# A change to a kernel

A Trainium2 kernel in raw Bass. Each change is traced through the code before it is run; then its result is given, and at the end why.

## The inputs

From the reference program:

~~~python
kernel_name = 'mk_flamingo_gated_d2_seqx_r8_927d6c'
~~~

The reference program's inputs, by name, type and shape:

~~~text
x: float32 [2, 512, 128]
ctx_1024: float32 [2, 154, 128]
g_xattn: float32 [2]
g_ffn: float32 [2]
L0_xattn_Wq: float32 [128, 1024]
L0_xattn_Wk: float32 [128, 1024]
L0_xattn_Wv: float32 [128, 1024]
L0_xattn_Wo: float32 [1024, 128]
L0_xattn_bo: float32 [128]
L0_xattn_q_gamma: float32 [64]
L0_xattn_q_beta: float32 [64]
L0_xattn_k_gamma: float32 [64]
L0_xattn_k_beta: float32 [64]
L0_ffn_w_router: float32 [8, 128]
L0_ffn_w_gate: float32 [256, 128]
L0_ffn_w_down: float32 [8, 128, 256]
L1_xattn_fm_w: float32 [8, 8]
L1_xattn_fm_b: float32 [8]
L1_xattn_fc_w: float32 [128, 256]
L1_xattn_fc_b: float32 [128]
L1_ffn_Wr: float32 [128, 8]
L1_ffn_br: float32 [8]
L1_ffn_W1: float32 [8, 128, 512]
L1_ffn_b1: float32 [8, 512]
L1_ffn_W2: float32 [8, 512, 128]
L1_ffn_b2: float32 [8, 128]
~~~

## The kernel

This version passes the check below. Parts that the changes do not touch are left out, as marked.

~~~python
from contextlib import ExitStack
import numpy as np
import concourse.bass as bass
from concourse import mybir
ALU = mybir.AluOpType
ACT = mybir.ActivationFunctionType
AX = mybir.AxisListType
F32 = mybir.dt.float32
F16 = mybir.dt.float16
BF16 = mybir.dt.bfloat16
U32 = mybir.dt.uint32
P = 128
B, N, D = 2, 512, 128
M = 154
KA, KC, KCP = 128, 26, 32
KW = KA + KCP
TB = N // P
T = B * TB
NH, HD = 16, 64
G = 4
NG = NH // G
GT = B * NG
EPS = 1e-5
# ... lines 24 to 26 left out
FD = 16
NB = (N * B + E1 * (P - 1)) // P
WS = 64.0
ROW = {}
# ... lines 31 to 35 left out
ROWS = _at
def build(nc, x_d, out_d, rows_d, ident_d, tri_d, ctx_d, wq_d, wk_d, wv_d, wo_d, fm_d,
          wgate_d, wdown_d, wrouter_d, fcw_d, wr_d, w1_d, b1_d, w2_d, b2_d):
    with ExitStack() as ctx:
        def sb(name, shape, dt=F32):
            return ctx.enter_context(nc.sbuf_tensor(name, shape, dt))
        def sem(name):
            return ctx.enter_context(nc.semaphore(name))
# ... lines 44 to 60 left out
        def row(name):
            a, b = ROW[name]
            return rows[:, a:b]
# ... lines 64 to 146 left out
        xs_d = nc.dram_tensor("sorted_tokens", (NB * P, D), F32, kind="Internal").ap()
        ys_d = nc.dram_tensor("sorted_outputs", (NB * P, D), F32, kind="Internal").ap()
        ps = ctx.enter_context(nc.psum_tensor("ps", [P, 8, 512], F32))
# ... lines 150 to 171 left out
        s_kd = sem("key_parts_dve")
        s_v1 = sem("value_ones")
        s_m1 = sem("minus_ones")
        s_k1 = sem("key_stacks_transposed")
        s_k1e = sem("key_stacks_out")
# ... lines 177 to 208 left out
        s_pool = sem("pool_chain")
# ... lines 210 to 245 left out
        def per_layer(name):
            return [sem(f"{name}{k}") for k in range(2)]
# ... lines 248 to 275 left out
        JOBS = (("kv", 0), ("kv", 1), ("q", 0), ("q", 1), ("q", 2), ("q", 3), ("kv", 2), ("kv", 3),
                ("q", 4), ("q", 5), ("q", 6), ("q", 7))
        NJ = len(JOBS)
        KTJOB = (3, 4, 5, 6, 9, 10, 11, 12)
        PROJ = []
# ... lines 281 to 287 left out
        def job_of(what, i):
            return JOBS.index(("q" if what == "q" else "kv", i))
        def pair(n):
            b = 2 * (n % 3)
            return ps[:, b:b + 2, :]
        def pair_of(what, i):
            return pair(PROJ.index((what, i)))
        kT1 = kT[:].bitcast(BF16)
        q_stack = (qs.rearrange("p t h a d -> p t h (a d)"), qs1.rearrange("p t h a d -> p t h (a d)"))
        q_T = (qT[:], qT[:].bitcast(BF16))
        ident_q = (ident16, identb)
        QK = (P, 6 * FD)
        SCALE = (1.0, D ** -0.5)
        KPARTS = ((kT[:, 0], kT[:, 1]), (kT1[:, 0],))
        QM = (P - 1, 6 * FD)
        SK = (P, P)
        VW = (HD + 1, 3 * (FD + 1))
        osums = (osum, osum1)
        def pv_parts(k, b, h, c):
            if k == 0:
                v = vc if c else va
                return ((0, v[:, 0, b, h, :]), (0, v[:, 1, b, h, :]), (1, v[:, 0, b, h, :]))
            v = (vc1 if c else va1)[:, b, h].rearrange("p a d -> p (a d)")
            return ((0, v), (1, v[:, 0:2 * V1]))
        def groups():
            return range(-2, GT + 1)
        def where(g, j):
            return G * g + j, g // NG, G * (g % NG) + j
        MROWS = (1, 2)
# ... lines 317 to 335 left out
            def scores(g, j):
                i, b, h = where(g, j)
                if j == 0:
                    pe.wait_ge(s_md[k], 16 * MROWS[k] * (g + 1))
                if i >= 2:
                    pe.wait_ge(s_e[k], i - 1)
                n = len(KPARTS[k])
                for q, kk in enumerate(KPARTS[k]):
                    last = pe.matmul(ps[:, 2 + i % 2, :], kk[0:SK[k], b, h, 0:KA], qTk[0:SK[k], g % 3, j, :],
                                     start=(q == 0), stop=(q == n - 1))
                last.then_inc(s_s2[k], 1)
            def scores_c(g):
                if g:
                    pe.wait_ge(s_ec[k], g)
                n = len(KPARTS[k])
                for q, kk in enumerate(KPARTS[k]):
                    for j in range(G):
                        i, b, h = where(g, j)
                        last = pe.matmul(ps[KCP * j:KCP * j + KCP, 4, :], kk[0:SK[k], b, h, KA:KW],
                                         qTk[0:SK[k], g % 3, j, :], start=(q == 0), stop=(q == n - 1),
                                         tile_position=(0, KCP * j))
                last.then_inc(s_s2c[k], 1)
            def stacks_ready(b):
                if k == 0:
                    pe.wait_ge(s_ql, TB * (b + 1))
                    pe.wait_ge(s_kl, NG * (b + 1))
                else:
                    pe.wait_ge(s_qd, 3 * (b + 1))
                    pe.wait_ge(s_qa, 2 * (b + 1))
                    pe.wait_ge(s_qp, b + 1)
# ... lines 366 to 396 left out
            def maxima_in(g):
                pe.wait_ge(s_ms[k], g + 1)
                if g >= 3:
                    pe.wait_ge(s_pve[k], G * (g - 2))
                for t in range(TB):
                    last = pe.transpose(m_ps[k][:, t * P:t * P + P],
                                        m_1[k][:, g % 2, t, 0:MROWS[k]].rearrange("p a j -> p (a j)"), ident_q[k][:])
                last.then_inc(s_mt[k], 1)
# ... lines 405 to 436 left out
        def queries_out(eng, k, g, half):
            o = ps[:, 5, :].bitcast(BF16 if k else F16)[0:QK[k], :].rearrange("p (u n) -> p u n", u=2)
            dst = q_T[k][0:QK[k], g % 3, 2 * half:2 * half + 2, :]
            eng.wait_ge(s_qt[k], 2 * g + half + 1)
            if half == 0:
                eng.activation(dst, o, ACT.Copy).then_inc(s_qea[k], 1)
            else:
                eng.tensor_copy(dst, o).then_inc(s_qed[k], 1)
        def maxima_to_stacks(sp, k, g):
            sp.wait_ge(s_me[k], g + 1)
            for a in range(MROWS[k]):
                sp.dma_start(q_T[k][QM[k] + a:QM[k] + a + 1, g % 3, :, :],
                             m_T[k][G * a:G * a + G, g % 2, :]).then_inc(s_md[k], 16)
        ORDER = (0, 1, 2, G, 3)
        def e32_free(eng, k, g, j):
            if g:
                eng.wait_ge(s_el[k], (G + 1) * (g - 1) + ORDER.index(j) + 1)
        def attention_act(act, k, beside=None):
            def exps(g, j):
                if k == 0 and g == 0 and j == 0:
                    act.wait_ge(s_kl, GT)
                i = G * g + j
                act.wait_ge(s_s2[k], i + 1)
                e32_free(act, k, g, j)
                act.activation(e32[:, j, :], ps[:, 2 + i % 2, :], ACT.Exp, scale=SCALE[k]).then_inc(s_e[k], 1)
            def exps_c(g):
                act.wait_ge(s_s2c[k], g + 1)
                e32_free(act, k, g, G)
                act.activation(e32[:, G, :], ps[:, 4, :], ACT.Exp, scale=SCALE[k]).then_inc(s_ec[k], 1)
            def values_out(g, j):
                i, b, h = where(g, j)
                act.wait_ge(s_pv[k], i + 1)
                act.activation(osums[k][:, TB * b:TB * b + TB, h, :],
                               ps[:, 6 + i % 2, 0:TB * VW[k]].rearrange("p (t d) -> p t d", t=TB),
                               ACT.Copy).then_inc(s_pve[k], 1)
# ... lines 472 to 512 left out
        def attention_dve(dve, k, link, beside=None):
            def lo(g):
                for n, j in enumerate(ORDER):
                    if n == 0:
                        dve.wait_ge(s_eha[k], g + 1)
                        if g >= 2:
                            dve.wait_ge(s_pv[k], G * (g - 1))
                    else:
                        dve.wait_ge(s_ehp[k], G * g + n)
                    dve.tensor_tensor(el[:, g % 2, j, :], e32[:, j, :], eh[:, g % 2, j, :], ALU.subtract)\
                       .then_inc(s_el[k], 1)
            def maxima(g, heads):
                for j in heads:
                    i = G * g + j
                    for half in range(2):
                        dve.wait_ge(s_s1[k], 2 * i + half + 1)
                        dve.tensor_reduce(mx[:, g % 2, 2 * half:2 * half + 2, j],
                                          ps[:, half, 0:2 * M].rearrange("p (u m) -> p u m", u=2),
                                          AX.X, ALU.max).then_inc(s_mx[k], 1)
            def maxima_split(g):
                dve.wait_ge(s_mx[k], 2 * G * (g + 1))
                if g >= 2:
                    dve.wait_ge(s_mt[k], g - 1)
                hi = m_1[k][:, g % 2, :, 0, :]
                if k == 0:
                    dve.tensor_copy(hi, mx[:, g % 2]).then_inc(s_ms[k], 1)
                else:
                    link(dve.tensor_copy(hi, mx[:, g % 2]))
                    dve.tensor_tensor(m_1[k][:, g % 2, :, 1, :], mx[:, g % 2], hi, ALU.subtract).then_inc(s_ms[k], 1)
# ... lines 542 to 552 left out
        on = qs_flat[:, 8192:12288].bitcast(F32)\
            .rearrange("p (z n) -> p z n", z=2)
        HCH = (NH * HD // P, NH * FD // P)
        oT = qs_flat[:, 12288:16384].rearrange("p (z l n) -> p z l n", z=2, l=2)
        def project_out_pe(pe, k, weights):
            C = HCH[k]
# ... lines 559 to 581 left out
        def project_out_act(act, k):
            C = HCH[k]
            for t in range(T):
                act.wait_ge(s_ot, T * k + t + 1)
                if t >= 2:
                    act.wait_ge(s_wo, T * k + t - 1)
                act.activation(oT[:, t % 2, 0, 0:C * P], ps[:, 2 * (t % 2):2 * (t % 2) + 2, :]
                               .rearrange("p a b -> p (a b)")[:, 0:C * P], ACT.Copy).then_inc(s_oh, 1)
        def normalised(eng, k, o, r, t):
            C, W = HCH[k], o.shape[3]
            if t >= 2:
                eng.wait_ge(s_ot, T * k + t - 1)
            return eng.tensor_tensor(on[:, t % 2, 0:C * P].rearrange("p (h d) -> p h d", d=W), o[:, t],
                                     r[:, t, :].unsqueeze(2).to_broadcast([P, NH, W]), ALU.mult)
        def project_out_pool(pool, k, o, r, first):
            pool.wait_ge(s_rs, k + 2)
            for t in range(first, T, 2):
                normalised(pool, k, o, r, t).then_inc(s_onp, 1)
        def project_out_dve(dve, k, o, r, midway, first):
            C = HCH[k]
# ... lines 602 to 614 left out
        def ln_pe(pe, k):
            for t in range(T):
                pe.wait_ge(s_xn, T * k + t + 1)
                pe.transpose(ps[:, 6 + t // 4, (t % 4) * P:(t % 4 + 1) * P], xn[:, t, :], ident[:]).then_inc(s_xt, 1)
        def halves(ap):
            return (ap[:, 0:N], ap[:, N:2 * N])
        def ln_act(act, k):
            for u in range(2):
                act.wait_ge(s_xt, T * k + TB * (u + 1))
                if k in (1, 3):
                    act.activation(halves(xnT)[u], ps[:, 6 + u, :], ACT.Copy).then_inc(s_xf, 1)
                if k < 3:
                    act.activation(halves(xh[:, 0, :])[u], ps[:, 6 + u, :], ACT.Copy).then_inc(s_xhi, 1)
        def ln_dve(dve, k):
            for u in range(2):
                dve.wait_ge(s_xhi, 2 * k + u + 1)
                dve.tensor_tensor(halves(xh[:, 1, :])[u], ps[:, 6 + u, :], halves(xh[:, 0, :])[u],
                                  ALU.subtract).then_inc(s_xlo, 1)
        def router_pe(pe, k):
            pe.wait_ge(s_xf, 2 * k + 2)
            pe.wait_ge(dma["small"], 5 * 16)
            for t in range(T):
                last = pe.matmul(ps[:, 5, t * 8:t * 8 + 8], xnT[:, t * P:t * P + P], wrt[:, k, :], start=True, stop=True)
            last.then_inc(s_rt, 1)
        DVE_TILES = (3, 5, 7)
        def x0_count(t):
            return sum(u not in DVE_TILES for u in range(t + 1))
        LG, EX, GA, MA, MB, KM, CO, TM = range(8)
        def wide(ap):
            return ap.unsqueeze(2).to_broadcast([P, T, 8])
        def iota():
            return rows[:, ROW["iota"][0]:ROW["iota"][1]].unsqueeze(1).to_broadcast([P, T, 8])
        def gates_dve(dve, k, link, meanwhile=None):
# ... lines 648 to 673 left out
        def gates_act(act, k):
            act.wait_ge(s_gm, k + 1)
            act.activation(gt[:, EX], gt[:, LG], ACT.Exp).then_inc(s_ge, 1)
# ... lines 677 to 723 left out
        def heads(ap):
            return ap.rearrange("p (h d) -> p h d", d=HD)
        def bc(ap, shape, axis):
            return ap.unsqueeze(axis).to_broadcast(shape)
        @block.vector
        def _(dve):
            links = [0]
            reciprocals = [0]
            def link(ins, to=None):
                if to is not None:
                    reciprocals[0] += 1
                    ins.then_inc(to, 1)
                    dve.wait_ge(to, reciprocals[0])
                    return
                links[0] += 1
                ins.then_inc(s_dve, 1)
                dve.wait_ge(s_dve, links[0])
            def rsqrt_newton(y, v, t):
                link(dve.tensor_tensor(t, y, y, ALU.mult))
                link(dve.scalar_tensor_tensor(out=t, in0=t, scalar=-0.5, in1=v, op0=ALU.mult, op1=ALU.mult))
                return dve.scalar_tensor_tensor(out=y, in0=t, scalar=1.5, in1=y, op0=ALU.add, op1=ALU.mult)
            def residual(k, u):
                dve.wait_ge(s_wo, T * k + TB * (u + 1))
                dve.wait_ge(s_bo, 2 * k + 2)
                xs = x[:, TB * u:TB * u + TB, :]
                dve.scalar_tensor_tensor(out=xs, in0=ps[:, 4 + u, :].rearrange("p (t d) -> p t d", t=TB),
                                         scalar=th[:, k:k + 1], in1=xs, op0=ALU.mult, op1=ALU.add).then_inc(s_x, 1)
                dve.wait_ge(s_x, 2 * k + u + 1)
                statistics_of(range(TB * u, TB * u + TB))
            def statistics_of(tiles, by_tile=False):
                for t in tiles:
                    if by_tile and t not in DVE_TILES:
                        dve.wait_ge(s_x0, x0_count(t))
                    i = dve.bn_stats(st[:, t, :], x[:, t, :])
                link(i)
                for t in tiles:
                    i = dve.bn_aggr(mv[:, t, :], st[:, t, :])
                if tiles[-1] == T - 1:
                    i.then_inc(s_mv, 1)
            def layernorm(k):
                dve.wait_ge(s_mv, k + 1)
                dve.tensor_scalar(lnv[:, 0, :], mv[:, :, 1], 1.0, EPS, ALU.mult, ALU.add).then_inc(s_lv, 1)
                dve.wait_ge(s_ly, k + 1)
                link(rsqrt_newton(lnv[:, 1, :], lnv[:, 0, :], lnv[:, 2, :]))
                for t in range(T):
                    dve.tensor_scalar(xn[:, t, :], x[:, t, :], mv[:, t, 0:1], lnv[:, 1, t:t + 1],
                                      ALU.subtract, ALU.mult).then_inc(s_xn, 1)
            def minus_means(w, i):
                link(dve.tensor_reduce(hmean[:, i, :], heads(w), AX.X, ALU.add, negate=True))
                return dve.tensor_scalar(hmean[:, i, :], hmean[:, i, :], 1.0 / HD, None, ALU.mult)
            def split_lo(w, k):
                dve.tensor_tensor(wsp[:, k, 1, :], w, wsp[:, k, 0, :], ALU.subtract).then_inc(s_wlo, 1)
# ... lines 776 to 781 left out
            L = HD - 1
# ... lines 783 to 795 left out
            link(dve.tensor_reduce(hmean[:, 0, :], wkc, AX.X, ALU.add))
            dve.wait_ge(s_betaT, 1)
            dve.tensor_copy(coc[:], ps[:, 6, 0:1]).then_inc(s_coc, 1)
            dve.wait_ge(s_whi, 2)
            split_lo(wv, 3)
            dve.wait_ge(s_wkm, 1)
            dve.tensor_copy(heads(wkm)[:, :, L], hmean[:, 0, :]).then_inc(s_wkm, 1)
            dve.wait_ge(s_wkm, 2)
            dve.wait_ge(s_whi, 3)
            split_lo(wkm, 2)
            def statistics(n):
                kind, i = JOBS[n]
                dst = ssk[:, 0, i, :] if kind == "kv" else ssq[:, 0, i, :]
                for half in range(2):
                    dve.wait_ge(s_sqr, 2 * n + half + 1)
                    hs = slice(half * NH // 2, (half + 1) * NH // 2)
                    last = dve.tensor_reduce(dst[:, hs], heads(sq[:, n % 2, :])[:, hs, :], AX.X, ALU.add)
                link(last)
                dve.tensor_scalar(dst, dst, 1.0 / HD, EPS, ALU.mult, ALU.add).then_inc(s_ss, 1)
            def normalised(n):
                kind, i = JOBS[n]
                dve.wait_ge(s_ry, n + 1)
                if kind == "kv":
                    link(rsqrt_newton(ssk[:, 1, i, :], ssk[:, 0, i, :], ssk[:, 2, i, :]))
                    if i == 2:
                        dve.wait_ge(s_kt, NG)
                    for half in range(2):
                        hs = slice(half * NH // 2, (half + 1) * NH // 2)
                        dve.wait_ge(s_proj, 2 * PROJ.index(("km", i)) + half + 1)
                        dve.tensor_tensor(km[:, i % 2, hs, 0, :], heads(pair_of("km", i)[:, half, :]),
                                          bc(ssk[:, 1, i, hs], [P, NH // 2, HD], 2), ALU.mult).then_inc(s_km, 1)
                else:
                    link(rsqrt_newton(ssq[:, 1, i, :], ssq[:, 0, i, :], ssq[:, 2, i, :]))
                    if i >= 2:
                        dve.wait_ge(s_qh, i - 1)
                        dve.wait_ge(s_ql, i - 1)
                    for half in range(2):
                        hs = slice(half * NH // 2, (half + 1) * NH // 2)
                        dve.tensor_tensor(qn[:, i % 2, hs, :], heads(pair_of("q", i)[:, half, :]),
                                          bc(ssq[:, 1, i, hs], [P, NH // 2, HD], 2), ALU.mult).then_inc(s_qn, 1)
            for n in range(NJ + 2):
                if n < NJ:
                    statistics(n)
                if n == 0:
                    dve.wait_ge(dma["wq"], 16)
                    minus_means(wq, 1).then_inc(s_hm, 1)
                if n == 1:
                    ln_dve(dve, 0)
                if 0 <= n - 1 < NJ:
                    normalised(n - 1)
                if n < NJ and JOBS[n][0] == "kv":
                    c = JOBS[n][1]
                    dve.wait_ge(s_vh, c + 1)
                    v = vc if c % 2 else va
                    pv = pair_of("v", c).rearrange("p a (h d) -> p (a h) d", d=HD)
                    dve.tensor_tensor(v[:, 1, c // 2, :, 0:HD], pv, v[:, 0, c // 2, :, 0:HD],
                                      ALU.subtract).then_inc(s_vl, 1)
                if n == 0:
                    dve.wait_ge(dma["x"], 16)
                    statistics_of(range(T))
                    layernorm(0)
            def batch_reciprocals(b):
                dve.wait_ge(s_pve[0], NH * (b + 1))
                link(dve.reciprocal(rsum[:, TB * b:TB * b + TB], osum[:, TB * b:TB * b + TB, :, HD]), s_rs)
            attention_dve(dve, 0, link, lambda it: batch_reciprocals(0) if it == GT - 3 else None)
            batch_reciprocals(1)
            project_out_dve(dve, 0, osum[:, :, :, 0:HD], rsum, lambda: residual(0, 0), 2)
            residual(0, 1)
            layernorm(1)
            ln_dve(dve, 1)
            def hidden_lo(c):
                dve.wait_ge(s_h0, c + 1)
                dve.tensor_tensor(hh0[:, c, 1, :], hs[:, c, :], hh0[:, c, 0, :], ALU.subtract).then_inc(s_l0, 1)
            hidden_lo(0)
            gates_dve(dve, 0, link, lambda: hidden_lo(1))
            dve.wait_ge(s_cum, 1)
            cum = ps[:, 4, 0:T * 8].rearrange("p (t e) -> p t e", t=T)
            link(dve.scalar_tensor_tensor(out=gt[:, KM], in0=cum, scalar=float(CAP), in1=gt[:, MA],
                                          op0=ALU.is_le, op1=ALU.mult))
            link(dve.tensor_tensor(gt[:, KM], gt[:, KM], gt[:, GA], ALU.mult))
            link(dve.tensor_reduce(g1[:, 0, :], gt[:, KM], AX.X, ALU.add))
            link(dve.tensor_scalar(g1[:, 0, :], g1[:, 0, :], 1.0, 1e-6, ALU.mult, ALU.add))
            link(dve.reciprocal(g1[:, 1, :], g1[:, 0, :]))
            link(dve.tensor_scalar(g1[:, 1, :], g1[:, 1, :], th[:, 2:3], 1.0 / WS, ALU.mult, ALU.mult))
            link(dve.tensor_tensor(gt[:, CO], gt[:, KM], wide(g1[:, 1, :]), ALU.mult))
            for t in range(T):
                dve.wait_ge(s_y0, t + 1)
                if t >= 2 and t - 2 not in DVE_TILES:
                    dve.wait_ge(s_x0, x0_count(t - 2))
                dve.tensor_tensor(yw[:, t % 2], ps[:, 2 * (t % 2):2 * (t % 2) + 2, :].rearrange("p a (e d) -> p (a e) d", d=D),
                                  bc(gt[:, CO, t, :], [P, E0, D], 2), ALU.mult).then_inc(s_yw, 1)
                if t in DVE_TILES:
                    dve.wait_ge(s_yw, t + 1)
                    link(dve.tensor_reduce(obo[:, 1, :], yw[:, t % 2].rearrange("p e d -> p d e"), AX.X, ALU.add))
                    link(dve.tensor_tensor(x[:, t, :], x[:, t, :], obo[:, 1, :], ALU.add))
                if t == 0:
                    dve.wait_ge(s_zk, 1)
                    fmb = row("fmb").unsqueeze(1).to_broadcast([P, 2 * B, D])
                    dve.tensor_tensor(zk.rearrange("p c h d -> p c (h d)"), ps[:, 5, :].rearrange("p (c n) -> p c n", n=D),
                                      fmb, ALU.add).then_inc(s_zb, 1)
                if t == 1:
                    below = kT1[QM[1]:P, 0].bitcast(F32)
                    link(dve.memset(below, 0.0))
                    pair_of_minus_ones = float(np.array([0xBF80BF80], np.uint32).view(np.float32)[0])
                    dve.memset(below[0:2], pair_of_minus_ones).then_inc(s_m1, 1)
                if t == 2:
                    dve.wait_ge(s_ka, 1)
                    dve.tensor_tensor(rk, fk, ks[:, :, :, 0, :], ALU.subtract).then_inc(s_kd, 1)
                if t == 3:
                    dve.wait_ge(s_ka, 5)
                    link(dve.tensor_tensor(ks[:, :, :, 4, :], rk, ks[:, :, :, 1, :], ALU.subtract))
                    dve.wait_ge(s_v1, 4)
                    for c in range(2 * B):
                        v = (vc1 if c % 2 else va1)[:, c // 2]
                        for part, slot in enumerate((0, 1, 4)):
                            last = dve.tensor_copy(v[:, :, part, 0:FD], ks[:, c, :, slot, :])
                    last.then_inc(s_kd, 1)
            statistics_of(range(T), True)
            layernorm(2)
            ln_dve(dve, 2)
            dve.wait_ge(s_zq, 1)
            fmb = row("fmb").unsqueeze(1).to_broadcast([P, T, D])
            dve.tensor_tensor(zq.rearrange("p t h d -> p t (h d)"), ps[:, 0:2, :].rearrange("p a (t n) -> p (a t) n", n=D),
                              fmb, ALU.add).then_inc(s_zqb, 1)
            for b in range(B):
                ts = slice(TB * b, TB * b + TB)
                dve.wait_ge(s_qa, 2 * b + 1)
                link(dve.tensor_tensor(rq[:, ts], fq[:, ts], qs1[:, ts, :, 0, :], ALU.subtract))
                dve.tensor_copy(qs1[:, ts, :, 2, :], rq[:, ts]).then_inc(s_qd, 1)
                dve.wait_ge(s_qd, 3 * b + 1)
                dve.tensor_tensor(qs1[:, ts, :, 5, :], rq[:, ts], qs1[:, ts, :, 2, :], ALU.subtract).then_inc(s_qd, 1)
                dve.tensor_copy(qs1[:, ts, :, 3, :], qs1[:, ts, :, 2, :]).then_inc(s_qd, 1)
            attention_dve(dve, 1, link)
            dve.wait_ge(s_os, GT - 2)
            for g in (GT - 2, GT - 1):
                i, b, h = where(g, 0)
                dve.wait_ge(s_pve[1], G * (g + 1))
                for t in range(TB * b, TB * b + TB):
                    last = dve.tensor_reduce(os1[:, t, h:h + G], osum1[:, t, h:h + G].rearrange("p h (a d) -> p h d a", a=3),
                                             AX.X, ALU.add)
            link(last)
            link(dve.reciprocal(rsum[:], os1[:, :, :, FD]), s_rs)
            project_out_dve(dve, 1, os1[:, :, :, 0:FD], rsum, lambda: residual(1, 0), 0)
            residual(1, 1)
            layernorm(3)
            gates_dve(dve, 1, link)
            dve.wait_ge(s_cum, 2)
            cum = ps[:, 4, 0:T * 8].rearrange("p (t e) -> p t e", t=T)
            total = ps[:, 4, T * 8:T * 8 + 8]
            NBL, FIRST, BASE, END = range(4)
            def w8(ap, axis):
                return ap.unsqueeze(axis).to_broadcast([P, 8, 8])
            link(dve.tensor_tensor(e88[:], w8(total, 2), w8(row("k128"), 1), ALU.is_gt))
            link(dve.tensor_reduce(e8[:, NBL], e88[:], AX.X, ALU.add))
            link(dve.tensor_tensor(e88[:], w8(e8[:, NBL], 1), row("before").rearrange("p (a b) -> p a b", a=8), ALU.mult))
            link(dve.tensor_reduce(e8[:, FIRST], e88[:], AX.X, ALU.add))
            dve.tensor_tensor(e8[:, END], e8[:, FIRST], e8[:, NBL], ALU.add)
            link(dve.tensor_scalar(e8[:, BASE], e8[:, FIRST], float(P), -1.0, ALU.mult, ALU.add))
            link(dve.tensor_tensor(gt[:, TM], cum, e8[:, BASE].unsqueeze(1).to_broadcast([P, T, 8]), ALU.add))
            link(dve.tensor_tensor(gt[:, TM], gt[:, TM], gt[:, MA], ALU.mult))
            link(dve.tensor_reduce(slots[:], gt[:, TM], AX.X, ALU.add))
            dve.tensor_copy(slots_i[:], slots[:]).then_inc(s_sl, 1)
            link(dve.tensor_tensor(boh[:], row("block").unsqueeze(2).to_broadcast([P, NB, E1]),
                                   e8[:, END].unsqueeze(1).to_broadcast([P, NB, E1]), ALU.is_ge))
            link(dve.tensor_reduce(bexp[:, 0], boh[:], AX.X, ALU.add))
            link(dve.tensor_scalar(bexp[:, 1], bexp[:, 0], float(E1 - 1), None, ALU.min))
            dve.tensor_copy(bexp_i[:], bexp[0:1, 1]).then_inc(s_be, 1)
            link(dve.tensor_tensor(boh[:], row("iota").unsqueeze(1).to_broadcast([P, NB, E1]),
                                   bexp[:, 1].unsqueeze(2).to_broadcast([P, NB, E1]), ALU.is_equal))
            dve.wait_ge(dma["small"], 5 * 16)
            for c in range(HC1):
                last = dve.tensor_tensor(b1w[:, :, c, :], boh[:], b1c[:, :, c].unsqueeze(1).to_broadcast([P, NB, E1]), ALU.mult)
            link(last)
            dve.tensor_reduce(b1s[:].rearrange("p b c -> p (b c)"), b1w.rearrange("p b c e -> p (b c) e"),
                              AX.X, ALU.add).then_inc(s_b1, 1)
            for u in range(2):
                dve.wait_ge(s_mT, T)
                dve.tensor_copy(maskT[:, u * 512:u * 512 + 512], ps[0:E1, 6 + u, :]).then_inc(s_mTe, 1)
            dve.wait_ge(s_b2, 1)
            dve.scalar_tensor_tensor(out=x[:], in0=ps[:, 4:6, :].rearrange("p a (t d) -> p (a t) d", d=D),
                                     scalar=th[:, 3:4], in1=x[:], op0=ALU.mult, op1=ALU.add).then_inc(s_x, 1)
            for q in range(4):
                b0, b1 = 4 * q, min(4 * q + 4, NB)
                dve.wait_ge(s_bh, q + 1)
                dve.tensor_tensor(xsT[:, 1, b0 * P:b1 * P], ps[:, 6 + q % 2, 0:(b1 - b0) * P], xsT[:, 0, b0 * P:b1 * P],
                                  ALU.subtract).then_inc(s_bl, 1)
            for b in range(NB):
                dve.wait_ge(s_h1h, b + 1)
                if b >= 4:
                    dve.wait_ge(s_y1, b - 3)
                dve.tensor_tensor(hT[:, b % 4, 1, :], h32[:, b % 4, :], hT[:, b % 4, 0, :], ALU.subtract).then_inc(s_h1l, 1)
            for u in range(2):
                dve.wait_ge(s_yg[u], 16 * TB)
                dve.wait_ge(s_x, 5)
                xu = x[:, TB * u:TB * u + TB, :]
                dve.scalar_tensor_tensor(out=xu, in0=y_tok[:, TB * u:TB * u + TB, :], scalar=th[:, 3:4], in1=xu,
                                         op0=ALU.mult, op1=ALU.add).then_inc(s_x, 1)
        @block.gpsimd
        def _(pool):
            pool.memset(qs[:, :, :, 0, HD - 1:HD], 1.0).then_inc(s_ones, 1)
            pool.memset(qs[:, :, :, 1, HD - 1:HD], 0.0).then_inc(s_ones, 1)
            for v in (va, vc):
                pool.memset(v[:, 0, :, :, HD:HD + 1], 1.0).then_inc(s_ones, 1)
                pool.memset(v[:, 1, :, :, HD:HD + 1], 0.0).then_inc(s_ones, 1)
            pool.memset(zeros, 0.0).then_inc(s_zr, 1)
            def cast(dst, src):
                return pool.tensor_scalar(dst, src, 1.0, 0.0, ALU.mult, ALU.add)
            pool.wait_ge(dma["ident"], 16)
            cast(ident16[:], ident[:]).then_inc(s_cst, 1)
            cast(identb[:], ident[:]).then_inc(s_cst, 1)
            pool.wait_ge(s_chi, 1)
            pool.tensor_tensor(c16[:, 1, :], ctxT.rearrange("p a b -> p (a b)"), c16[:, 0, :],
                               ALU.subtract).then_inc(s_clo, 1)
            pool.wait_ge(s_wc, 1)
            pool.wait_ge(s_beta, 1)
            pool.tensor_tensor(heads(wkm), heads(wk), bc(co[:, 0, :], [P, NH, HD], 1), ALU.mult).then_inc(s_wkp, 1)
            pool.wait_ge(s_wkp, 1)
            pool.tensor_tensor(heads(wkm)[:, :, 0:HD - 1], heads(wkm)[:, :, 0:HD - 1],
                               heads(wkm)[:, :, HD - 1:HD].to_broadcast([P, NH, HD - 1]),
                               ALU.subtract).then_inc(s_wkm, 1)
            pool.wait_ge(dma["tri"], 16)
            cast(trib[:], tri).then_inc(s_cst, 1)
            pool.memset(onesb[:], 1.0).then_inc(s_cst, 1)
            pool.wait_ge(s_hm, 1)
            pool.tensor_tensor(heads(wq), heads(wq), bc(hmean[:, 1, :], [P, NH, HD], 2), ALU.add).then_inc(s_wc, 1)
            pool.wait_ge(s_wc, 2)
            pool.wait_ge(s_whi, 4)
            pool.tensor_tensor(wsp[:, 0, 1, :], wq, wsp[:, 0, 0, :], ALU.subtract).then_inc(s_clo, 1)
            pool.memset(km[:, :, :, 1, HD - 1:HD], 0.0).then_inc(s_ones, 1)
            for n in range(NJ + 2):
                if 0 <= n - 1 < NJ and JOBS[n - 1][0] == "kv":
                    c = JOBS[n - 1][1]
                    pool.wait_ge(s_km, 2 * (c + 1))
                    if c == 2:
                        pool.wait_ge(s_kt, NG)
                    cast(km[:, c % 2, :, 1, 0:HD - 1], km[:, c % 2, :, 0, 0:HD - 1]).then_inc(s_km2, 1)
                if 0 <= n - 2 < NJ and JOBS[n - 2][0] == "q":
                    t = JOBS[n - 2][1]
                    pool.wait_ge(s_qh, t + 1)
                    pool.tensor_tensor(qs[:, t, :, 1, 0:HD - 1], qn[:, t % 2, :, 0:HD - 1],
                                       qs[:, t, :, 0, 0:HD - 1], ALU.subtract).then_inc(s_ql, 1)
                if n in KTJOB:
                    g = KTJOB.index(n)
                    pool.wait_ge(s_kf, g + 1)
                    b, h = g // NG, G * (g % NG)
                    pool.wait_ge(s_kh, g + 1)
                    pool.tensor_tensor(kT[:, 1, b, h:h + G, :], kf[:, g % 2, :, :], kT[:, 0, b, h:h + G, :],
                                       ALU.subtract).then_inc(s_kl, 1)
            def beside0(g):
                if g == 2:
                    pool.wait_ge(s_whi, 5)
                    pool.tensor_tensor(wsp[:, 4, 1, :], wo, wsp[:, 4, 0, :], ALU.subtract).then_inc(s_clo, 1)
                if g == 3:
                    pool.wait_ge(s_tanh, 1)
                    pool.wait_ge(s_xn, T)
                    pool.tensor_scalar(obo[:, 0, :], row("bo"), th[:, 0:1], 0.0, ALU.mult, ALU.add).then_inc(s_bo, 1)
                    pool.wait_ge(s_bo, 1)
                    pool.tensor_tensor(x[:], x[:], obo[:, 0, :].unsqueeze(1).to_broadcast([P, T, D]),
                                       ALU.add).then_inc(s_bo, 1)
                if g == GT - 2:
                    pool.wait_ge(s_rs, 1)
                    pool.wait_ge(s_qt[0], 2 * GT)
                    normalised(pool, 0, osum[:, :, :, 0:HD], rsum, 0).then_inc(s_on, 1)
                    normalised(pool, 0, osum[:, :, :, 0:HD], rsum, 1).then_inc(s_onp, 1)
            attention_pool(pool, 0, beside0)
            project_out_pool(pool, 0, osum[:, :, :, 0:HD], rsum, 3)
            links = [0]
            def link(ins):
                links[0] += 1
                ins.then_inc(s_pool, 1)
                pool.wait_ge(s_pool, links[0])
            pool.wait_ge(dma["wgate"], 16)
            pool.wait_ge(dma["wdown"], 16)
            pool.wait_ge(s_qt[0], 2 * GT)
            wd_hi, wd_lo = (wds[:, w].rearrange("p c n -> p (c n)") for w in range(2))
            for w, hi, lo in ((wgf, wgs[:, 0, :], wgs[:, 1, :]), (wdf, wd_hi, wd_lo)):
                pool.tensor_scalar(hi, w, WS, 0.0, ALU.mult, ALU.add)
                link(pool.tensor_scalar(w, w, WS, 0.0, ALU.mult, ALU.add))
                pool.tensor_tensor(lo, w, hi, ALU.subtract).then_inc(s_wg, 1)
            pool.wait_ge(dma["fcw"], 16)
            pool.wait_ge(dma["small"], 5 * 16)
            cast(fms[:, 0, :], fm[:])
            link(cast(fcs[:, 0, :], fcf))
            pool.tensor_tensor(fms[:, 1, :], fm[:], fms[:, 0, :], ALU.subtract).then_inc(s_fms, 1)
            pool.tensor_tensor(fcs[:, 1, :], fcf, fcs[:, 0, :], ALU.subtract).then_inc(s_fms, 1)
            pool.wait_ge(s_pv[0], B * NH)
            for v in (va1, vc1):
                pool.memset(v[:, :, :, 0, FD:V1], 1.0).then_inc(s_v1, 1)
                pool.memset(v[:, :, :, 1:3, FD:V1], 0.0).then_inc(s_v1, 1)
            for t in range(T):
                if t in DVE_TILES:
                    continue
                pool.wait_ge(s_yw, t + 1)
                for half in (4, 2, 1):
                    link(pool.tensor_tensor(yw[:, t % 2, 0:half, :], yw[:, t % 2, 0:half, :],
                                            yw[:, t % 2, half:2 * half, :], ALU.add))
                pool.tensor_tensor(x[:, t, :], x[:, t, :], yw[:, t % 2, 0, :], ALU.add).then_inc(s_x0, 1)
            pool.wait_ge(s_xn, 2 * T + T)
            pool.tensor_scalar(obo[:, 1, :], row("fcb"), th[:, 1:2], 0.0, ALU.mult, ALU.add).then_inc(s_bo, 1)
            pool.wait_ge(s_bo, 3)
            pool.tensor_tensor(x[:], x[:], obo[:, 1, :].unsqueeze(1).to_broadcast([P, T, D]), ALU.add).then_inc(s_bo, 1)
            for b in range(B):
                ts = slice(TB * b, TB * b + TB)
                pool.wait_ge(s_fq, 2 * b + 2)
                cast(qs1[:, ts, :, 1, :], fq[:, ts]).then_inc(s_qp, 1)
            def weights_lo(e):
                pool.wait_ge(s_wh, e + 1)
                for v in range(2):
                    pool.tensor_tensor(w1s[:, e, 1, 512 * v:512 * v + 512], w1f[:, e % 2, v, :],
                                       w1s[:, e, 0, 512 * v:512 * v + 512], ALU.subtract).then_inc(s_wl, 1)
            def parts_summed(g):
                i, b, h = where(g, 0)
                pool.wait_ge(s_pve[1], G * (g + 1))
                o3 = osum1[:, TB * b:TB * b + TB, h:h + G]
                o1 = os1[:, TB * b:TB * b + TB, h:h + G]
                link(pool.tensor_tensor(o1, o3[:, :, :, 0:V1], o3[:, :, :, V1:2 * V1], ALU.add))
                pool.tensor_tensor(o1, o1, o3[:, :, :, 2 * V1:3 * V1], ALU.add).then_inc(s_os, 1)
            def beside(g):
                if g >= 2:
                    parts_summed(g - 2)
                if g < GT - 1:
                    weights_lo(g)
            attention_pool(pool, 1, beside)
            project_out_pool(pool, 1, os1[:, :, :, 0:FD], rsum, 1)
            weights_lo(E1 - 1)
            pool.wait_ge(s_sl, 1)
            pool.wait_ge(s_zs, 16)
            for t in range(T):
                pool.indirect_dma_start(out=xs_d, out_offset=bass.IndirectOffsetOnAxis(ap=slots_i[:, t:t + 1], axis=0),
                                        in_=xn[:, t, :], in_offset=None).then_inc(s_sc, 16)
            for b in range(NB):
                pool.wait_ge(s_h1, HC1 * (b + 1))
                if b >= 4:
                    pool.wait_ge(s_y1, b - 3)
                cast(hT[:, b % 4, 0, :], h32[:, b % 4, :]).then_inc(s_h1h, 1)
            pool.wait_ge(s_ys, 64)
            for t in range(T):
                pool.indirect_dma_start(out=y_tok[:, t, :], out_offset=None, in_=ys_d,
                                        in_offset=bass.IndirectOffsetOnAxis(ap=slots_i[:, t:t + 1], axis=0))\
                    .then_inc(s_yg[t // TB], 16)
        @block.scalar
        def _(act):
            links = [0]
            def link(ins):
                links[0] += 1
                ins.then_inc(s_act, 1)
                act.wait_ge(s_act, links[0])
            def rsqrt_first(y, v):
                link(act.activation(y, v, ACT.Ln))
                return act.activation(y, y, ACT.Exp, scale=-0.5)
            act.preload_act_table(ACT.Tanh)
            act.wait_ge(dma["rows"], 16)
            act.activation(th[:], rows[:, ROW["gx"][0]:ROW["gf"][1]], ACT.Tanh).then_inc(s_tanh, 1)
            act.preload_act_table_set("natural_log_exp_and_others")
            act.wait_ge(dma["ctx"], 16)
            act.activation(c16[:, 0, :], ctxT.rearrange("p a b -> p (a b)"), ACT.Copy).then_inc(s_chi, 1)
            act.wait_ge(s_wc, 1)
            act.activation(wsp[:, 1, 0, :], wk, ACT.Copy).then_inc(s_whi, 1)
            act.wait_ge(dma["wv"], 16)
            act.activation(wsp[:, 3, 0, :], wv, ACT.Copy).then_inc(s_whi, 1)
            act.wait_ge(s_wkm, 2)
            act.activation(wsp[:, 2, 0, :], wkm, ACT.Copy).then_inc(s_whi, 1)
            for n in range(NJ + 2):
                if n < NJ:
                    kind, i = JOBS[n]
                    what = "k" if kind == "kv" else "q"
                    if n >= 2:
                        act.wait_ge(s_ss, n - 1)
                    for half in range(2):
                        act.wait_ge(s_proj, 2 * PROJ.index((what, i)) + half + 1)
                        act.activation(sq[:, n % 2, half * 512:half * 512 + 512], pair_of(what, i)[:, half, :],
                                       ACT.Square).then_inc(s_sqr, 1)
                if 0 <= n - 1 < NJ:
                    kind, i = JOBS[n - 1]
                    act.wait_ge(s_ss, n)
                    st_ = ssk if kind == "kv" else ssq
                    rsqrt_first(st_[:, 1, i, :], st_[:, 0, i, :]).then_inc(s_ry, 1)
                if n < NJ and JOBS[n][0] == "kv":
                    c = JOBS[n][1]
                    act.wait_ge(s_proj, 2 * (PROJ.index(("v", c)) + 1))
                    v = vc if c % 2 else va
                    pv = pair_of("v", c).rearrange("p a (h d) -> p (a h) d", d=HD)
                    act.activation(v[:, 0, c // 2, :, 0:HD], pv, ACT.Copy).then_inc(s_vh, 1)
                if n == 0:
                    act.wait_ge(s_wc, 2)
                    act.activation(wsp[:, 0, 0, :], wq, ACT.Copy).then_inc(s_whi, 1)
                    act.wait_ge(s_lv, 1)
                    rsqrt_first(lnv[:, 1, :], lnv[:, 0, :]).then_inc(s_ly, 1)
                if n == 1:
                    ln_act(act, 0)
                if 0 <= n - 2 < NJ and JOBS[n - 2][0] == "q":
                    t = JOBS[n - 2][1]
                    act.wait_ge(s_qn, 2 * (t + 1))
                    act.activation(qs[:, t, :, 0, 0:HD - 1], qn[:, t % 2, :, 0:HD - 1], ACT.Copy).then_inc(s_qh, 1)
                if n in KTJOB:
                    g = KTJOB.index(n)
                    act.wait_ge(s_coc, 1)
                    act.wait_ge(s_kt, g + 1)
                    if g >= 2:
                        act.wait_ge(s_kl, g - 1)
                    act.activation(kf[:, g % 2, :, :].rearrange("p (a h) k -> p a (h k)", a=2),
                                   ps[:, 6:8, 0:2 * KW], ACT.Identity, bias=coc[:]).then_inc(s_kf, 1)
                    act.wait_ge(s_kf, g + 1)
                    b, h = g // NG, G * (g % NG)
                    if g == 0:
                        act.wait_ge(s_zs, 16)
                    act.activation(kT[:, 0, b, h:h + G, :], kf[:, g % 2, :, :], ACT.Copy).then_inc(s_kh, 1)
                if n == NJ - 2:
                    act.wait_ge(dma["wo"], 16)
                    act.activation(wsp[:, 4, 0, :], wo, ACT.Copy).then_inc(s_whi, 1)
            attention_act(act, 0)
            project_out_act(act, 0)
            def layernorm(k):
                act.wait_ge(s_lv, k + 1)
                rsqrt_first(lnv[:, 1, :], lnv[:, 0, :]).then_inc(s_ly, 1)
                ln_act(act, k)
            layernorm(1)
            act.preload_act_table(ACT.Silu)
            for c in range(2):
                act.wait_ge(s_hp, c + 1)
                act.activation(hs[:, c, :], ps[:, 2 * c:2 * c + 2, :].rearrange("p a b -> p (a b)"), ACT.Silu,
                               scale=1.0 / WS).then_inc(s_hs, 1)
                act.wait_ge(s_hs, c + 1)
                act.activation(hh0[:, c, 0, :], hs[:, c, :], ACT.Copy).then_inc(s_h0, 1)
            act.preload_act_table_set("natural_log_exp_and_others")
            gates_act(act, 0)
            act.wait_ge(s_zb, 1)
            act.activation(fk[:, :, :, 0:8], zk, ACT.Exp).then_inc(s_fk, 1)
            act.activation(fk[:, :, :, 8:16], zk, ACT.Exp, scale=-1.0).then_inc(s_fk, 1)
            act.wait_ge(s_fk, 2)
            for slot in (0, 2, 5):
                act.activation(ks[:, :, :, slot, :], fk, ACT.Copy).then_inc(s_ka, 1)
            act.wait_ge(s_kd, 1)
            for slot in (1, 3):
                act.activation(ks[:, :, :, slot, :], rk, ACT.Copy).then_inc(s_ka, 1)
            for g in range(GT):
                act.wait_ge(s_k1, g + 1)
                b, h = g // NG, G * (g % NG)
                act.activation(kT1[0:6 * FD, 0, b, h:h + G, :],
                               ps[:, 6 + g % 2, :].bitcast(BF16)[0:6 * FD, 0:G * KW].rearrange("p (h k) -> p h k", h=G),
                               ACT.Copy).then_inc(s_k1e, 1)
            act.wait_ge(s_k1, GT)
            act.activation(qT[QM[1]:P].bitcast(F32).rearrange("p z j n -> p (z j n)").rearrange("p (a n) -> p a n", n=P),
                           ident[QM[1]:P].unsqueeze(1).to_broadcast([P - QM[1], 3 * G * N // 2 // P, P]),
                           ACT.Copy, scale=0.0).then_inc(s_m1, 1)
            layernorm(2)
            act.wait_ge(s_zqb, 1)
            for b in range(B):
                ts = slice(TB * b, TB * b + TB)
                act.activation(fq[:, ts, :, 0:8], zq[:, ts], ACT.Exp).then_inc(s_fq, 1)
                act.activation(fq[:, ts, :, 8:16], zq[:, ts], ACT.Exp, scale=-1.0).then_inc(s_fq, 1)
                act.wait_ge(s_fq, 2 * b + 2)
                act.activation(qs1[:, ts, :, 0, :], fq[:, ts], ACT.Copy).then_inc(s_qa, 1)
                act.activation(qs1[:, ts, :, 4, :], fq[:, ts], ACT.Copy).then_inc(s_qa, 1)
            def weights_hi(e):
                act.wait_ge(dma_e[e % 2], 32 * (e // 2 + 1))
                act.activation(w1s[:, e, 0, :], w1f[:, e % 2].rearrange("p v n -> p (v n)"), ACT.Copy).then_inc(s_wh, 1)
            attention_act(act, 1, weights_hi)
            project_out_act(act, 1)
            layernorm(3)
            gates_act(act, 1)
            act.preload_act_table(ACT.Gelu)
            for q in range(4):
                b0, b1 = 4 * q, min(4 * q + 4, NB)
                act.wait_ge(s_bt, q + 1)
                act.activation(xsT[:, 0, b0 * P:b1 * P], ps[:, 6 + q % 2, 0:(b1 - b0) * P], ACT.Copy).then_inc(s_bh, 1)
            act.wait_ge(s_b1, 1)
            def block_out(b):
                act.wait_ge(s_y1, b + 1)
                act.activation(ys_rows[:, b, :], ps[:, 2 + b % 2, 0:D], ACT.Copy).then_inc(s_ye, 1)
            for b in range(NB):
                act.wait_ge(s_h1p, b + 1)
                if b >= 4:
                    act.wait_ge(s_h1l, b - 3)
                for c in range(HC1):
                    act.activation(h32[:, b % 4, c * P:(c + 1) * P], ps[:, b % 2, c * P:(c + 1) * P], ACT.Gelu,
                                   bias=b1s[:, b, c:c + 1]).then_inc(s_h1, 1)
                if b >= 3:
                    block_out(b - 3)
            for b in range(NB - 3, NB):
                block_out(b)
        @block.tensor
        def _(pe):
            pe.wait_ge(dma["ident"], 16)
            pe.wait_ge(s_beta, 1)
            pe.transpose(ps[:, 6, 0:P], co[:, 3:5, :].rearrange("p a d -> p (a d)"), ident[:]).then_inc(s_betaT, 1)
            def project(n, xs, k):
                for half in range(2):
                    banks_free(n - 3, half)
                    for i, (a, w) in enumerate(((0, 0), (0, 1), (1, 0))):
                        last = pe.matmul(pair(n)[:, half, :], xs[a], wsp[:, k, w, half * 512:half * 512 + 512],
                                         start=(i == 0), stop=(i == 2))
                    last.then_inc(s_proj, 1)
            def keys_transposed(g):
                b, h0 = g // NG, G * (g % NG)
                if g == 0:
                    pe.wait_ge(s_ones, 7)
                    pe.wait_ge(s_xlo, 2)
                else:
                    pe.wait_ge(s_kf, g)
                pe.wait_ge(s_km2, 2 * b + 2)
                for j in range(G):
                    for c, (w, at) in enumerate(((KA, 0), (KCP, KA))):
                        o = (j % 2) * KW + at
                        last = pe.transpose(ps[:, 6 + j // 2, o:o + w],
                                            km[0:w, c, h0 + j].rearrange("p a d -> p (a d)"), ident[0:w, 0:w])
                last.then_inc(s_kt, 1)
            def banks_free(n, half):
                if n < 0:
                    return
                what, i = PROJ[n]
                if what == "k":
                    pe.wait_ge(s_sqr, 2 * job_of(what, i) + half + 1)
                elif what == "km":
                    pe.wait_ge(s_km, 2 * i + half + 1)
                elif what == "v":
                    pe.wait_ge(s_vl, i + 1)
                else:
                    pe.wait_ge(s_qn, 2 * i + half + 1)
            pe.wait_ge(s_chi, 1)
            for n, (what, i) in enumerate(PROJ):
                if n == 0:
                    pe.wait_ge(s_wlo, 1)
                    pe.wait_ge(s_clo, 1)
                if (what, i) == ("km", 0):
                    pe.wait_ge(s_wlo, 3)
                if (what, i) == ("v", 0):
                    pe.wait_ge(s_wlo, 2)
                if (what, i) == ("q", TB):
                    pe.wait_ge(s_xlo, 2)
                if (what, i) == ("q", 0):
                    pe.wait_ge(s_xlo, 1)
                    pe.wait_ge(s_clo, 2)
                if what == "q":
                    project(n, [xh[:, j, i * P:i * P + P] for j in range(2)], 0)
                else:
                    project(n, [c16[:, j, i * P:i * P + P] for j in range(2)], {"k": 1, "km": 2, "v": 3}[what])
                if (what, i) == ("v", 1):
                    pe.wait_ge(s_coc, 1)
                    ln_pe(pe, 0)
                if what in "qv" and job_of(what, i) in KTJOB:
                    keys_transposed(KTJOB.index(job_of(what, i)))
            keys_transposed(GT - 1)
            pe.wait_ge(s_qn, 2 * T)
            pe.wait_ge(s_kf, GT)
            pe.wait_ge(s_ones, 6)
# ... lines 1342 to 1345 left out
            HILO = ((0, 0), (0, 1), (1, 0))
# ... lines 1347 to 1405 left out
            pe.wait_ge(s_zqb, 1)
            pe.wait_ge(s_m1, 2)
            attention_pe(pe, 1)
            project_out_pe(pe, 1, lambda w, c: fcs[:, w, c * P:(c + 1) * P])
# ... lines 1410 to 1430 left out
            def block_in(q):
                pe.wait_ge(s_xl[q // 2], 16)
                if q >= 2:
                    pe.wait_ge(s_bl, q - 1)
                for b in range(4 * q, min(4 * q + 4, NB)):
                    last = pe.transpose(ps[:, 6 + q % 2, (b % 4) * P:(b % 4 + 1) * P], xs_rows[:, b, :], ident[:])
                last.then_inc(s_bt, 1)
            def block_hidden(b):
                if b >= 2:
                    pe.wait_ge(s_h1, HC1 * (b - 1))
                for c in range(HC1):
                    for i, (v, a) in enumerate(HILO):
                        w = w1s[:, bass.ds(expert[b], 1), v, c * P:(c + 1) * P].rearrange("p a n -> p (a n)")
                        last = pe.matmul(ps[:, b % 2, c * P:(c + 1) * P], w, xsT[:, a, b * P:(b + 1) * P],
                                         start=(i == 0), stop=(i == 2))
                last.then_inc(s_h1p, 1)
# ... lines 1447 to 1468 left out
NAMES = ("rows", "ident", "tri", "ctx", "wq", "wk", "wv", "wo", "fm", "wgate", "wdown", "wrouter",
         "fcw", "wr", "w1", "b1", "w2", "b2")
def laid_out(i):
    f = {k: np.asarray(v) for k, v in i.items()}
    row = np.zeros((1, ROWS), np.float32)
    for name, v in (("bo", f["L0_xattn_bo"]), ("gq", f["L0_xattn_q_gamma"]), ("bq", f["L0_xattn_q_beta"]),
                    ("gk", f["L0_xattn_k_gamma"]), ("bk", f["L0_xattn_k_beta"]), ("gx", f["g_xattn"]),
                    ("gf", f["g_ffn"]), ("fmb", np.tile(f["L1_xattn_fm_b"], NH)), ("fcb", f["L1_xattn_fc_b"]),
                    ("br", f["L1_ffn_br"]), ("iota", np.arange(8)), ("k128", P * np.arange(8)),
                    ("before", np.tril(np.ones((8, 8)), -1).reshape(-1)), ("block", np.arange(NB))):
        row[0, ROW[name][0]:ROW[name][1]] = v
    c = f["ctx_1024"]
    tiles = []
    for b in range(B):
        tiles.append(c[b, :KA])
        tiles += [np.concatenate([c[b, KA:M], c[b, :KCP - KC]])] * G
    fm = np.zeros((NH, 8, NH, 8), np.float32)
    for h in range(NH):
        fm[h, :, h, :] = f["L1_xattn_fm_w"].T
    return {
        "x": f["x"].reshape(B * N, D), "rows": row, "ident": np.eye(P, dtype=np.float32),
        "tri": np.triu(np.ones((P, P), np.float32)),
        "ctx": np.concatenate(tiles).T.reshape(D, 2 * B, P),
        "wq": f["L0_xattn_Wq"], "wk": f["L0_xattn_Wk"], "wv": f["L0_xattn_Wv"], "wo": f["L0_xattn_Wo"],
        "fm": fm.reshape(P, P), "wgate": f["L0_ffn_w_gate"].T,
# ... lines 1494 to 1498 left out
def kernel(**inputs):
    from concourse import bacc
    from concourse.bass_utils import run_bass_kernel_spmd
    nc = bacc.Bacc("TRN2", target_bir_lowering=False, num_devices=1)
    arrays = {k: np.ascontiguousarray(v) for k, v in laid_out(inputs).items()}
    aps = {k: nc.dram_tensor(k + "_in", v.shape, mybir.dt.from_np(v.dtype), kind="ExternalInput").ap()
           for k, v in arrays.items()}
    out = nc.dram_tensor("out", (B * N, D), F32, kind="ExternalOutput").ap()
    build(nc, aps["x"], out, *[aps[k] for k in NAMES])
    r = run_bass_kernel_spmd(nc, [{k + "_in": v for k, v in arrays.items()}], core_ids=[0])
    return r.results[0]["out"].reshape(B, N, D)
~~~

## The check

Each version is built for the chip and then run in the instruction-level simulator with its race detector on. The run must end, and the outputs must be finite and agree with the reference within bounds. A version can fail by a data race, a semaphore race, a deadlock, NaN or inf, wrong values, a read of memory that it has not written, or a refusal by the build. The simulator fills memory that was never written with NaN and refuses most reads of bytes that still belong to an earlier tile.

## Change 1, to the kernel above

~~~diff
--- before.py
+++ after.py
@@ -893,11 +893,6 @@
                     fmb = row("fmb").unsqueeze(1).to_broadcast([P, 2 * B, D])
                     dve.tensor_tensor(zk.rearrange("p c h d -> p c (h d)"), ps[:, 5, :].rearrange("p (c n) -> p c n", n=D),
                                       fmb, ALU.add).then_inc(s_zb, 1)
-                if t == 1:
-                    below = kT1[QM[1]:P, 0].bitcast(F32)
-                    link(dve.memset(below, 0.0))
-                    pair_of_minus_ones = float(np.array([0xBF80BF80], np.uint32).view(np.float32)[0])
-                    dve.memset(below[0:2], pair_of_minus_ones).then_inc(s_m1, 1)
                 if t == 2:
                     dve.wait_ge(s_ka, 1)
                     dve.tensor_tensor(rk, fk, ks[:, :, :, 0, :], ALU.subtract).then_inc(s_kd, 1)
@@ -1082,6 +1077,12 @@
             for v in (va1, vc1):
                 pool.memset(v[:, :, :, 0, FD:V1], 1.0).then_inc(s_v1, 1)
                 pool.memset(v[:, :, :, 1:3, FD:V1], 0.0).then_inc(s_v1, 1)
+            below = kT1[QM[1]:P, 0].bitcast(F32)
+            pool.wait_ge(s_v1, 4)
+            link(pool.memset(below, 0.0))
+            pair_of_minus_ones = float(np.array([0xBF80BF80], np.uint32).view(np.float32)[0])
+            pool.memset(below[0:2], pair_of_minus_ones).then_inc(s_m1, 1)
+            pool.wait_ge(s_m1, 1)
             for t in range(T):
                 if t in DVE_TILES:
                     continue
@@ -1234,11 +1235,11 @@
                 act.activation(kT1[0:6 * FD, 0, b, h:h + G, :],
                                ps[:, 6 + g % 2, :].bitcast(BF16)[0:6 * FD, 0:G * KW].rearrange("p (h k) -> p h k", h=G),
                                ACT.Copy).then_inc(s_k1e, 1)
+            layernorm(2)
             act.wait_ge(s_k1, GT)
             act.activation(qT[QM[1]:P].bitcast(F32).rearrange("p z j n -> p (z j n)").rearrange("p (a n) -> p a n", n=P),
                            ident[QM[1]:P].unsqueeze(1).to_broadcast([P - QM[1], 3 * G * N // 2 // P, P]),
                            ACT.Copy, scale=0.0).then_inc(s_m1, 1)
-            layernorm(2)
             act.wait_ge(s_zqb, 1)
             for b in range(B):
                 ts = slice(TB * b, TB * b + TB)
~~~

### Trace

1. The diff, hunk by hunk.
   - Hunk 1 (DVE, `t == 1`): removes the zero fill of `below = kT1[QM[1]:P, 0]`, its `link`, the memset of `below[0:2]` and its `s_m1` increment.
   - Hunk 2 (Pool, after the `va1`/`vc1` memsets): adds `pool.wait_ge(s_v1, 4)`, the two memsets with `link` on `s_pool`, `.then_inc(s_m1, 1)` and `pool.wait_ge(s_m1, 1)`.
   - Hunk 3 (ACT): moves `layernorm(2)` ahead of `act.wait_ge(s_k1, GT)` and the `qT[96:128]` zero fill that increments `s_m1`.

2. DVE neighbours of the removed block. `links[0]` is a build-time count, so the later `s_dve` targets stay consistent. Does any later DVE instruction need the lost completion wait?
   - At t=2 the product writes `yw[:, 0]` after `s_x0 >= x0_count(0)` = 1.
   - `rk` waits `s_ka >= 1`, and ACT issues that after `s_fk >= 2`.
   - At t=3, `rk` is read after `s_ka >= 5`; ACT's fourth and fifth increments follow `s_kd >= 1`, the `rk` completion.
   - `yw[:, 1]` waits `x0_count(1)` = 2.

   Each has its own wait.

3. Operands on Pool. `QM[1]` = 6*16 = 96, so `below` covers partitions 96..127 of SBUF, with free shape 2 x 16 x 80 fp32 (KW = 160 bf16 elements become 80 words). `below[0:2]` is partitions 96 and 97. No PSUM operand is involved. The word 0xBF80BF80 is a finite fp32 value and holds two bf16 -1.0. `kT1` and `QM` are defined in the enclosing `build`, and Pool's `link` is defined above, before the weight splits.

4. The two memsets overlap on partitions 96 and 97. Are they ordered? `link(pool.memset(below, 0.0))` waits for its own `s_pool` increment before the second is issued. The final contents are -1 in rows 96 and 97, and 0 in rows 98..127, as before.

5. Does the earlier Pool write meet layer-0 reads of `kT`? Pool has passed `pool.wait_ge(s_pv[0], B * NH)` = 32. The last value products consume exponentials of the last score group, and the Trainium skill (TensorE page) states that matmuls finish in program order, so the score reads of `kT` are over. The older `kT` writes by ACT and Pool fed those matmuls. ACT's layer-1 writes go to `kT1[0:6 * FD, ...]`, partitions 0..95, which are disjoint from 96..127. Declarations of other buffers in lines 64 to 146 are left out, so sharing of `kT` bytes by the FFN buffers cannot be checked.

6. Semaphore question: can ACT's increment satisfy `pool.wait_ge(s_m1, 1)`? In the new order ACT first runs `layernorm(2)`:
   - `act.wait_ge(s_lv, 3)` needs the third DVE `layernorm`.
   - That one follows `statistics_of(range(T), True)`, which waits `s_x0`: 1 at t=0, 3 at t=4, and 5 at t=6.
   - All five `s_x0` increments come from the Pool loop, placed after `pool.wait_ge(s_m1, 1)`.

   Thus ACT's `s_m1` increment can occur only after Pool's wait has passed. The level 1 has one possible source.

7. PE's `pe.wait_ge(s_m1, 2)`: one increment from Pool and one from ACT give exactly 2, so both fills have landed before `attention_pe(pe, 1)` reads `kk[0:128]`.

8. Hunk 3 and bytes. The loop's last trip, g=7, already waits `s_k1 >= 8`, so the PSUM copies still precede `ln_act`'s reads of banks 6 and 7. Can the later zero fill erase maxima rows 96 and 97? `maxima_to_stacks` waits `s_me[1]`; its source transposes in `maxima_in` belong to PE's attention, after `s_m1 >= 2`. `queries_out` writes `0:QK[1]` = 96 partitions only, also after PE transposes. The fill therefore comes first. `ident` is only read.

9. Cycle check.
   - Pool's new waits concern its own four `s_v1` increments, its own link and its own `s_m1` increment; none depends on ACT or DVE.
   - DVE at t=3 waits `s_v1 >= 4`, already issued.
   - ACT's `layernorm(2)` needs `s_xt` from `ln_pe`, which needs DVE's `s_xn`, after Pool's `s_x0`.
   - The printed `s_m1` wait on PE stands after `s_zqb`, whose inputs need `layernorm(2)` but not the zero fill.

   Lines 1347 to 1405 are left out; the printed chain has no loop.

10. Pool timing: the memset precedes `pool.wait_ge(s_yw, 1)`, so it only delays the first sum. The SBUF page of the Trainium skill describes a shared-port block between DVE and GpSimd; that costs time, not values.

11. Weighing: no fault follows from printed lines. The riskiest access is the earlier Pool write to `kT1[96:128]`, closed against layer-0 readers by `s_pv[0] >= 32` and towards layer-1 readers by `pe.wait_ge(s_m1, 2)`. The riskiest wait, `s_m1 >= 1`, is closed through `s_x0` and `s_lv`. A residual doubt is a hidden alias of `kT` bytes. The forecast is that this version will pass.

Verdict before the run: it passes the check (chance of passing: 80 in 100).

### Result

The version passed the check.

## Why change 1 passed

A near version failed with a data race:

~~~text
RaceCondition: Serialization hazard (Pool instruction with Q7 core 6 writing SBUF partitions 96-111 then Pool instruction with Q7 core 0 writing SBUF partitions 96-111): the earlier instruction is Pool instruction #96 and engine Pool is only synchronized with Pool instructions through #90 when the current instruction issues; two Q7 cores both reading, or both writing, the same 16 SBUF partitions at the same time can corrupt data and hang the Pool engine (seen on trn2 hardware). Make the Pool engine wait for the earlier instruction's completion before it issues the current one.
Earlier instruction:
[cut]
~~~

From that version to this one:

~~~diff
--- before.py
+++ after.py
@@ -1079,7 +1079,9 @@
                 pool.memset(v[:, :, :, 1:3, FD:V1], 0.0).then_inc(s_v1, 1)
             below = kT1[QM[1]:P, 0].bitcast(F32)
+            pool.wait_ge(s_v1, 4)
             link(pool.memset(below, 0.0))
             pair_of_minus_ones = float(np.array([0xBF80BF80], np.uint32).view(np.float32)[0])
             pool.memset(below[0:2], pair_of_minus_ones).then_inc(s_m1, 1)
+            pool.wait_ge(s_m1, 1)
             for t in range(T):
                 if t in DVE_TILES:
~~~

The new fill starts at partition 96. The rule comes from the message, with the Pool core count taken as settled: cores count from the operand's start partition. Two cores must not both write the same 16 partitions without a completion wait. So `below` puts core 0 on partitions 96-111, while the full-height memsets of `va1` and `vc1` just before it put core 6 there. The buffers differ, but the hazard is on the partitions.

The near version lacks both `pool.wait_ge(s_v1, 4)` and `pool.wait_ge(s_m1, 1)`. Its message names core 6 writing, then core 0 writing, with the earlier instruction #96 and synchronization only through #90. Six unwaited instructions fit that gap: the `fms` and `fcs` subtractions and the four memsets after the linked `fcs` cast. The pair is therefore likely the last `vc1` memset and `pool.memset(below, 0.0)`. `pool.wait_ge(s_v1, 4)` closes it.

`pool.wait_ge(s_m1, 1)` closes the mirror case: core 0 filling `below[0:2]`, then core 6 in the first `yw` addition. `s_yw` is raised by DVE and does not cover that memset. A version missing only this wait was not run. In the original kernel DVE did this fill, so no Pool core pair arose. The `s_m1` wait is single-sourced, because ACT reaches its increment only after the `s_x0` chain.

On a chip. No chip run of this version is shown, and a pass in the simulator leaves that open.

The trace in hindsight. The outcome was right, but the decisive risk was not named: step 9 treated the new waits only as a possible cycle, and step 6 only as a semaphore race. Neither asked which Q7 cores share partitions 96-111. Step 6 is false in "3 at t=4": `x0_count(4)` counts tiles 0, 1, 2 and 4, which is 4; the value 3 belongs to t=2. Its conclusion stands, since 5 is still needed at t=6. Step 10 is right for this version that the memset "only delays the first sum", but the ground it gives, the place before `pool.wait_ge(s_yw, 1)`, is not enough: without `pool.wait_ge(s_m1, 1)` the fill and that sum would be an unordered core 0 and core 6 pair. Step 5 leaned on left-out buffer declarations and attention lines; step 8 on left-out `attention_pe` lines. The pass settles the `kT` alias doubt for the simulator.

To carry over. When a Pool compute instruction with a nonzero start partition is placed among full-height Pool instructions, check for a completion wait on both sides of it, even if the buffers are disjoint, because different Q7 cores then work on the same 16 partitions.
